# A change to a kernel

A Trainium2 kernel in raw Bass. Each change is traced through the code before it is run; then its result is given, and at the end why.

## The inputs

From the reference program:

~~~python
kernel_name = 'mk_cond_resid_d2_seqx_r2_7f5997'
_drawn_inputs = setup_inputs
def setup_inputs(seed: int=0):
    np.random.seed(seed)
    _w = jnp.asarray
    def _rec_inputs():
        import jax
        import jax.numpy as jnp
        _rk = jax.random.key(seed)
        x = -0.000125 + 0.9999 * jax.random.normal(jax.random.fold_in(_rk, 1), (8, 512, 512), jnp.float32)
        _lenS = 512 - jax.random.randint(jax.random.fold_in(_rk, 7), (8,), 0, max(1, 512 // 4) + 1, jnp.int32)
        _lenS2 = 512 - jax.random.randint(jax.random.fold_in(_rk, 8), (8,), 0, max(1, 512 // 4) + 1, jnp.int32)
        cond_1024 = 0.00513981 + 1.0024 * jax.random.normal(jax.random.fold_in(_rk, 11), (8, 512), jnp.float32)
        return (x, cond_1024)
    x, cond_1024 = _rec_inputs()
    def _L0_cond_setup():
        import jax, jax.numpy as jnp
        import numpy as np
        IN_FEATURES = 512
        OUT_FEATURES = 512
        BATCH = 32
        SEQ = 512
        EPS = 1e-08
        key = jax.random.key(seed)
        k1, k2, k3 = jax.random.split(key, 3)
        Efou = jax.random.normal(k1, (BATCH, SEQ, IN_FEATURES), dtype=jnp.float32)
        y = jax.random.normal(k2, (BATCH, IN_FEATURES), dtype=jnp.float32)
        weight = jax.random.normal(k3, (IN_FEATURES, OUT_FEATURES), dtype=jnp.float32)
        return {'Efou': Efou, 'y': y, 'weight': weight}
    _L0_cond_all = _L0_cond_setup()
    _L0_cond_in = {k: v for k, v in _L0_cond_all.items() if k in ('weight',)}
    del _L0_cond_all
    def _L1_cond_setup():
        import jax, jax.numpy as jnp
        import numpy as np
        EPS = 1e-08
        key = jax.random.key(seed)
        ks = jax.random.split(key, 8)
        B, S, D, H = (8, 1024, 512, 512)
        scale = 1.0 / np.sqrt(D)
        return {'input_seq': jax.random.normal(ks[0], (B, S, D), dtype=jnp.float32), 'initial_hidden': jax.random.normal(ks[1], (B, H), dtype=jnp.float32), 'W_f': jax.random.normal(ks[2], (H, D), dtype=jnp.float32) * scale, 'b_f': jnp.zeros((H,), dtype=jnp.float32), 'W_i': jax.random.normal(ks[3], (H, D), dtype=jnp.float32) * scale, 'b_i': jnp.zeros((H,), dtype=jnp.float32), 'W_h': jax.random.normal(ks[4], (H, D), dtype=jnp.float32) * scale, 'b_h': jnp.zeros((H,), dtype=jnp.float32)}
    _L1_cond_all = _L1_cond_setup()
    _L1_cond_in = {k: v for k, v in _L1_cond_all.items() if k in ('W_f', 'b_f', 'W_i', 'b_i', 'W_h', 'b_h')}
    del _L1_cond_all
    return {'x': x, 'cond_1024': cond_1024, 'L0_cond_weight': _L0_cond_in['weight'], 'L1_cond_W_f': _L1_cond_in['W_f'], 'L1_cond_b_f': _L1_cond_in['b_f'], 'L1_cond_W_i': _L1_cond_in['W_i'], 'L1_cond_b_i': _L1_cond_in['b_i'], 'L1_cond_W_h': _L1_cond_in['W_h'], 'L1_cond_b_h': _L1_cond_in['b_h']}
def setup_inputs(seed=0):
    import zlib
    import numpy as np
    out = dict(_drawn_inputs(seed))
    spreads = {'L1_cond_b_f': (0.0, 0.8), 'L1_cond_b_i': (0.0, 0.8), 'L1_cond_b_h': (0.0, 0.8)}
    factors = {'L1_cond_W_f': 6.228, 'L1_cond_W_i': 7.557, 'L1_cond_W_h': 4.47}
    for name, (base, spread) in spreads.items():
        noise = np.random.default_rng([zlib.crc32(name.encode()), seed]).standard_normal(out[name].shape)
        drawn = base * np.exp(spread * noise) if base else spread * noise
        out[name] = jnp.asarray(drawn.astype(out[name].dtype))
    for name, factor in factors.items():
        out[name] = (out[name] * factor).astype(out[name].dtype)
    return out
~~~

## The kernel

This version passes the check below. Lines that stand in the diff are not repeated here, as marked.

~~~python
from contextlib import ExitStack
import numpy as np
import concourse.bass as bass
from concourse import mybir
F32 = mybir.dt.float32
F32R = mybir.dt.float32r
ALU = mybir.AluOpType
ACT = mybir.ActivationFunctionType
P = 128
B, S, D = 8, 512, 512
KT = D // P
TU = 2
UNITS = B * KT // TU
GATES = 3
LAYER_EPS = 1e-8
GATE_EPS = 1e-8
Y_SCALE = float(np.float32(1.0) / np.sqrt(np.float32(D)))
LN_EXP_SET = "natural_log_exp_and_others"
def build(nc, x_d, y_d, bias_d, w_d, out_d):
    with ExitStack() as ctx:
        def sbuf(name, shape, dt=F32):
            return ctx.enter_context(nc.sbuf_tensor(name, shape, dt))
        def bank(name):
            return ctx.enter_context(nc.psum_tensor(name, [P, S], F32))
        def sem(name):
            return ctx.enter_context(nc.semaphore(name))
        w_hi = [sbuf(f"w_hi{m}", [P, KT, D], F32R) for m in range(1 + GATES)]
        w_lo = [sbuf(f"w_lo{m}", [P, KT, D], F32R) for m in range(1 + GATES)]
        y = sbuf("y", [P, KT, B])
# ... lines 30 to 35 stand in the diff
        demod = sbuf("demod", [P, KT, B])
        x_in = [sbuf(f"x_in{p}", [P, KT, S]) for p in range(2)]
        xs_hi = [sbuf(f"xs_hi{p}", [P, KT, S], F32R) for p in range(2)]
        xs_lo = [sbuf(f"xs_lo{p}", [P, KT, S], F32R) for p in range(2)]
        x1 = [sbuf(f"x1_{p}", [P, KT, S]) for p in range(2)]
        x1_hi = [sbuf(f"x1_hi{p}", [P, KT, S], F32R) for p in range(2)]
        x1_lo = [sbuf(f"x1_lo{p}", [P, KT, S], F32R) for p in range(2)]
        work = sbuf("work", [P, 2, 5, TU, S])
        forget = [work[:, p, 0] for p in range(2)]
        value = [work[:, p, 1] for p in range(2)]
# ... lines 46 to 65 stand in the diff
        w_hi_done = sem("w_hi_done")
        w_lo_done = sem("w_lo_done")
        xs_hi_done = sem("xs_hi_done")
        xs_lo_done = sem("xs_lo_done")
        layer0_mm = sem("layer0_mm")
        x1_done = sem("x1_done")
        x1_hi_done = sem("x1_hi_done")
        x1_lo_done = sem("x1_lo_done")
        gate_mm = [sem(f"gate_mm{g}") for g in range(GATES)]
        sig_f_done = sem("sig_f_done")
        sig_i_done = sem("sig_i_done")
        gsum_done = sem("gsum_done")
        cand_done = sem("cand_done")
        ln_done = sem("ln_done")
        seed_done = sem("seed_done")
        newton_done = sem("newton_done")
        recip_done = sem("recip_done")
        fnorm_done = sem("fnorm_done")
        info_done = sem("info_done")
        ret_done = sem("ret_done")
        suffix_done = sem("suffix_done")
# ... lines 87 to 186 stand in the diff
            def split_w(m):
                act.wait_ge(w_loaded[m], 16)
                act.activation(w_hi[m][:], stage[m], ACT.Copy).then_inc(w_hi_done, 1)
            def sigmoids(b, ht, v):
                n = KT * b + ht
                for g, (dst, done) in enumerate(((forget[v], sig_f_done), (value[v], sig_i_done))):
                    act.wait_ge(gate_mm[g], n + 1)
                    act.activation(dst[:, ht % TU, :], gate_ps[g][ht % 2][:], ACT.Sigmoid,
                                   bias=bias[:, g, ht:ht + 1]).then_inc(done, 1)
            def recip_seed(u, v):
                act.preload_act_table_set(LN_EXP_SET)
                act.wait_ge(gsum_done, TU * u + TU)
                act.activation(seed[v], gsum[v], ACT.Ln).then_inc(ln_done, 1)
                act.wait_ge(ln_done, u + 1)
# ... lines 201 to 276 stand in the diff
                dve.wait_ge(x1_hi_done, KT * b + ht + 1)
                dve.tensor_tensor(x1_lo[q][:, ht, :], x1[q][:, ht, :], x1_hi[q][:, ht, :].bitcast(F32),
                                  ALU.subtract).then_inc(x1_lo_done, 1)
            def gate_sum(b, ht, v):
                t = ht % TU
# ... lines 282 to 302 stand in the diff
                dve.wait_ge(ret_done, u + 1)
                for t in range(TU):
                    dve.tensor_tensor_scan(forget[v][:, t, ::-1], ret[v][:, t, ::-1],
                                           ret[v][:, t, ::-1], 1.0, ALU.mult, ALU.bypass)\
                        .then_inc(suffix_done, 1)
            def scaled_info(u, v):
# ... lines 309 to 430 stand in the diff
    from concourse.bass_utils import run_bass_kernel_spmd
    def tiled(a):
        return np.asarray(a).reshape(KT, P, -1).transpose(1, 0, 2)
    arrays = {
        "x": np.ascontiguousarray(np.asarray(x).reshape(B, S, KT, P).transpose(0, 3, 2, 1)),
        "y": np.ascontiguousarray(tiled(np.asarray(cond_1024).T)),
        "bias": np.ascontiguousarray(np.stack(
            [np.asarray(v).reshape(KT, P).T for v in (L1_cond_b_f, L1_cond_b_i, L1_cond_b_h)], axis=1)),
        "w": np.ascontiguousarray(np.stack(
            [tiled(L0_cond_weight)] + [tiled(np.asarray(w).T) for w in (L1_cond_W_f, L1_cond_W_i, L1_cond_W_h)])),
    }
    nc = bacc.Bacc("TRN2", target_bir_lowering=False, num_devices=1)
    aps = {n: nc.dram_tensor("in_" + n, a.shape, F32, kind="ExternalInput").ap() for n, a in arrays.items()}
    out = nc.dram_tensor("out", (B, P, KT, S), F32, kind="ExternalOutput").ap()
    build(nc, aps["x"], aps["y"], aps["bias"], aps["w"], out)
    r = run_bass_kernel_spmd(nc, [{"in_" + n: a for n, a in arrays.items()}], core_ids=[0])
    return np.ascontiguousarray(r.results[0]["out"].transpose(0, 3, 2, 1)).reshape(B, S, D)
~~~

## The check

Each version is built for the chip and then run in the instruction-level simulator with its race detector on. The run must end, and the outputs must be finite and agree with the reference within bounds. A version can fail by a data race, a semaphore race, a deadlock, NaN or inf, wrong values, a read of memory that it has not written, or a refusal by the build. The simulator fills memory that was never written with NaN and refuses most reads of bytes that still belong to an earlier tile.

## Change 1, to the kernel above

~~~diff
--- before.py
+++ after.py
@@ -30,6 +30,7 @@
         bias = sbuf("bias", [P, GATES, KT])
         ys = sbuf("ys", [P, KT, B])
         ys_sq = sbuf("ys_sq", [P, KT, B])
+        ys_sq_parts = sbuf("ys_sq_parts", [P, KT, 2, B], F32R)
         demod_sum = sbuf("demod_sum", [P, KT, B])
         demod_root = sbuf("demod_root", [P, KT, B])
         demod_seed = sbuf("demod_seed", [P, KT, B])
@@ -46,20 +47,28 @@
         gsum = [work[:, p, 2] for p in range(2)]
         seed = [work[:, p, 3] for p in range(2)]
         ret = [work[:, p, 4] for p in range(2)]
-        stage = [x1[0][:], work[:, 0, 0:4].rearrange("p a t s -> p (a t) s")[:, 0:4],
-                 work[:, 0, 0:4].rearrange("p a t s -> p (a t) s")[:, 4:8],
-                 work[:, 1, 0:4].rearrange("p a t s -> p (a t) s")[:, 0:4]]
-        w0_sq = x1[1]
+        even, odd = (work[:, p, 0:4].rearrange("p a t s -> p (a t) s") for p in range(2))
+        stage = [x1[0][:], even[:, 0:KT], even[:, KT:2 * KT], odd[:, 0:KT]]
+        w0_sq, w0_sq_hi, w0_sq_lo = x1[1], x1_hi[1], x1_lo[1]
         layer0_ps = [bank(f"layer0_ps{i}") for i in range(2)]
         gate_ps = [[bank(f"gate_ps{g}_{i}") for i in range(2)] for g in range(GATES)]
-        demod_ps = layer0_ps[1]
+        demod_ps = gate_ps[2][0]
+        early_ps = {(0, 0): layer0_ps[0], (0, 1): layer0_ps[1], (0, 2): gate_ps[0][0],
+                    (0, 3): gate_ps[1][0], (1, 0): gate_ps[0][1], (1, 1): gate_ps[1][1]}
+        late_cand_ps = [gate_ps[2][0], gate_ps[2][1], layer0_ps[0], layer0_ps[1]]
         y_loaded = sem("y_loaded")
         bias_loaded = sem("bias_loaded")
+        w0_loaded = [sem(f"w0_loaded{kt}") for kt in range(KT)]
         w_loaded = [sem(f"w_loaded{m}") for m in range(1 + GATES)]
+        x0_loaded = [sem(f"x0_loaded{kt}") for kt in range(KT)]
         x_loaded = [sem(f"x_loaded{p}") for p in range(2)]
         out_stored = [sem(f"out_stored{p}") for p in range(2)]
+        tail_stored = sem("tail_stored")
         ys_done = sem("ys_done")
+        w0_hi_done = sem("w0_hi_done")
+        w0_lo_done = sem("w0_lo_done")
         w0_sq_done = sem("w0_sq_done")
+        w0_sq_lo_done = sem("w0_sq_lo_done")
         demod_mm = sem("demod_mm")
         demod_step = sem("demod_step")
         root_done = sem("root_done")
@@ -87,100 +96,146 @@
         scaled_done = sem("scaled_done")
         prefix_done = sem("prefix_done")
         cumsum_done = sem("cumsum_done")
-        hidden_done = sem("hidden_done")
-        out_done = sem("out_done")
+        prefix_added = sem("prefix_added")
+        cumsum_added = sem("cumsum_added")
+        tail_prefix_added = [sem(f"tail_prefix_added{h}") for h in range(2)]
+        tail_scale_done = sem("tail_scale_done")
+        tail_scaled_done = sem("tail_scaled_done")
+        tail_cumsum_done = sem("tail_cumsum_done")
+        tail_out_done = sem("tail_out_done")
         UNIT_ORDER = [[("gates", 0), ("layer0", 0), ("gates", 1), ("layer0", 1)],
                       [("gates", 2), ("layer0", 2), ("layer0", 3), ("gates", 3)]]
+        FIRST_ORDER = [[("gates", 0), ("gates", 1)], UNIT_ORDER[1]]
+        TAIL_ORDER = [[("gates", 0), ("gates", 1)], [("gates", 2), ("gates", 3)]]
+        LAST = B - 1
         block = ctx.enter_context(nc.Block())
         @block.sync
         def _(sp):
-            def load_x(b, q):
-                sp.dma_start(x_in[q][:], x_d[b]).then_inc(x_loaded[q], 16)
             def reload_x(b, q):
                 sp.wait_ge(x1_done, KT * (b - 2) + KT)
-                load_x(b, q)
+                sp.dma_start(x_in[q][:], x_d[b]).then_inc(x_loaded[q], 16)
             def store(u, b, q, h):
-                sp.wait_ge(out_done, u + 1)
+                sp.wait_ge(cumsum_added, 16 * (u + 1))
                 sp.dma_start(out_d[b, :, TU * h:TU * h + TU, :],
                              x1[q][:, TU * h:TU * h + TU, :]).then_inc(out_stored[h], 16)
-            sp.dma_start(y[:], y_d).then_inc(y_loaded, 16)
-            sp.dma_start(stage[0], w_d[0]).then_inc(w_loaded[0], 16)
-            load_x(0, 0)
+            for kt in range(KT):
+                sp.dma_start(stage[0][:, kt, :], w_d[0, :, kt, :]).then_inc(w0_loaded[kt], 16)
+            sp.dma_start(x_in[1][:], x_d[1]).then_inc(x_loaded[1], 16)
             for m in (1, 2, 3):
                 sp.dma_start(stage[m], w_d[m]).then_inc(w_loaded[m], 16)
             sp.dma_start(bias[:], bias_d).then_inc(bias_loaded, 16)
-            load_x(1, 1)
             reload_x(2, 0)
             with sp.Fori(0, 2) as j:
                 for q in range(2):
                     for h in range(2):
                         store(4 * j + 2 * q + h, 2 * j + q, q, h)
                     reload_x(2 * j + 3 + q, 1 - q)
-            for b in range(4, B):
+            for b in range(4, LAST):
                 for h in range(2):
                     store(2 * b + h, b, b % 2, h)
                 if b == 4:
                     reload_x(7, 1)
+            for ht in range(KT):
+                sp.wait_ge(tail_out_done, ht + 1)
+                sp.dma_start(out_d[LAST, :, ht, :], x1[LAST % 2][:, ht, :]).then_inc(tail_stored, 16)
             for h in range(2):
-                sp.wait_ge(out_stored[h], 16 * B)
+                sp.wait_ge(out_stored[h], 16 * LAST)
+            sp.wait_ge(tail_stored, 16 * KT)
+        @block.gpsimd
+        def _(pool):
+            def add(addend, done, u, q, h):
+                pool.dma_start(x1[q][:, TU * h:TU * h + TU, :], addend, accum_op=ALU.add)\
+                    .then_inc(done, 16)
+            def hidden(u, q, h):
+                pool.wait_ge(prefix_done, TU * u + TU)
+                add(ret[h], prefix_added, u, q, h)
+                pool.wait_ge(cumsum_done, TU * u + TU)
+                pool.wait_ge(prefix_added, 16 * (u + 1))
+                add(value[h], cumsum_added, u, q, h)
+            for u in range(UNITS - 2):
+                hidden(u, u // 2 % 2, u % 2)
+            for k in range(2):
+                pool.wait_ge(prefix_done, TU * (14 + k) + TU)
+                add(ret[k], tail_prefix_added[k], 14 + k, 1, k)
         @block.tensor
         def _(pe):
-            def split_product(ps, m, ht, x_hi, x_lo, ready, base):
+            def product(ps, m, ht, kt, x_hi, x_lo):
                 cols = slice(ht * P, ht * P + P)
+                pe.matmul(ps[:], w_hi[m][:, kt, cols], x_hi[:, kt, :], start=kt == 0, stop=False)
+                pe.matmul(ps[:], w_lo[m][:, kt, cols], x_hi[:, kt, :], start=False, stop=False)
+                return pe.matmul(ps[:], w_hi[m][:, kt, cols], x_lo[:, kt, :], start=False,
+                                 stop=kt == KT - 1)
+            def layer0(b, q, ht, ps=None):
+                n = KT * b + ht
+                if ps is None:
+                    ps = layer0_ps[ht % 2]
+                    pe.wait_ge(x1_done, n - 1)
                 for kt in range(KT):
-                    if ready is not None:
-                        pe.wait_ge(ready, base + kt + 1)
-                    pe.matmul(ps[:], w_hi[m][:, kt, cols], x_hi[:, kt, :], start=kt == 0, stop=False)
-                    pe.matmul(ps[:], w_lo[m][:, kt, cols], x_hi[:, kt, :], start=False, stop=False)
-                    last = pe.matmul(ps[:], w_hi[m][:, kt, cols], x_lo[:, kt, :], start=False,
-                                     stop=kt == KT - 1)
-                return last
-            def layer0(b, q, ht, first):
-                n = KT * b + ht
-                if not first or ht >= 2:
-                    pe.wait_ge(x1_done, n - 1)
-                split_product(layer0_ps[ht % 2], 0, ht, xs_hi[q], xs_lo[q],
-                              xs_lo_done if ht == 0 else None, KT * b).then_inc(layer0_mm, 1)
+                    if ht == 0:
+                        pe.wait_ge(xs_lo_done, KT * b + kt + 1)
+                    last = product(ps, 0, ht, kt, xs_hi[q], xs_lo[q])
+                last.then_inc(layer0_mm, 1)
+            def gate(g, b, q, ht, ps):
+                for kt in range(KT):
+                    if ht == 0 and g == 0:
+                        pe.wait_ge(x1_lo_done, KT * b + kt + 1)
+                    last = product(ps, 1 + g, ht, kt, x1_hi[q], x1_lo[q])
+                last.then_inc(gate_mm[g], 1)
+            def bank_read(g, n):
+                pe.wait_ge((sig_f_done, sig_i_done, cand_done)[g], n - 1)
             def gates(b, q, ht, first):
-                n = KT * b + ht
                 for g in range(GATES):
                     if first and ht == 0:
-                        pe.wait_ge(w_lo_done, 2 + g)
-                    if not first or ht >= 2:
-                        pe.wait_ge((sig_f_done, sig_i_done, cand_done)[g], n - 1)
-                    split_product(gate_ps[g][ht % 2], 1 + g, ht, x1_hi[q], x1_lo[q],
-                                  x1_lo_done if ht == 0 and g == 0 else None, KT * b)\
-                        .then_inc(gate_mm[g], 1)
-            def phase(b, q, first=False, last=False):
+                        pe.wait_ge(w_lo_done, 1 + g)
+                    if first and ht < 2:
+                        pe.wait_ge(x1_done, KT + 2 * ht)
+                    else:
+                        bank_read(g, KT * b + ht)
+                    gate(g, b, q, ht, gate_ps[g][ht % 2])
+            def phase(b, q, order=UNIT_ORDER, first=False):
                 for h in range(2):
-                    for what, ht in UNIT_ORDER[h]:
+                    for what, ht in order[h]:
                         if what == "gates":
                             gates(b, q, ht, first)
-                        elif not last:
-                            layer0(b + 1, 1 - q, ht, False)
-            pe.wait_ge(ys_done, 2)
-            pe.wait_ge(w0_sq_done, 1)
-            for ht in range(KT):
+                        else:
+                            layer0(b + 1, 1 - q, ht)
+            for kt in range(KT):
+                pe.wait_ge(w0_lo_done, kt + 1)
+                pe.wait_ge(xs_lo_done, kt + 1)
+                for ht in range(KT):
+                    last = product(early_ps[0, ht], 0, ht, kt, xs_hi[0], xs_lo[0])
+                    if kt == KT - 1:
+                        last.then_inc(layer0_mm, 1)
+            pe.wait_ge(ys_done, 4)
+            pe.wait_ge(w0_sq_lo_done, 1)
+            for ht in range(KT):
+                cols = slice(ht * P, ht * P + P)
+                c = 2 * B * ht
                 for kt in range(KT):
-                    last = pe.matmul(demod_ps[:, ht * B:ht * B + B], w0_sq[:, kt, ht * P:ht * P + P],
-                                     ys_sq[:, kt, :], start=kt == 0, stop=kt == KT - 1)
+                    pe.matmul(demod_ps[:, c:c + 2 * B], w0_sq_hi[:, kt, cols],
+                              ys_sq_parts[:, kt].rearrange("p a b -> p (a b)"), start=kt == 0, stop=False)
+                    last = pe.matmul(demod_ps[:, c:c + B], w0_sq_lo[:, kt, cols],
+                                     ys_sq_parts[:, kt, 0, :], start=False, stop=kt == KT - 1)
             last.then_inc(demod_mm, 1)
-            pe.wait_ge(w_lo_done, 1)
-            for ht in range(KT):
-                if ht == 1:
-                    pe.wait_ge(demod_step, 1)
-                layer0(0, 0, ht, True)
-            phase(0, 0, first=True)
+            for ht in range(2):
+                layer0(1, 1, ht, early_ps[1, ht])
+            phase(0, 0, FIRST_ORDER, first=True)
             with pe.Fori(0, 3) as j:
                 phase(2 * j + 1, 1)
                 phase(2 * j + 2, 0)
-            phase(B - 1, 1, last=True)
+            for ht in range(KT):
+                for g in range(2):
+                    bank_read(g, KT * LAST + ht)
+                    gate(g, LAST, LAST % 2, ht, gate_ps[g][ht % 2])
+            for ht in range(KT):
+                if ht < 2:
+                    bank_read(2, KT * LAST + ht)
+                gate(2, LAST, LAST % 2, ht, late_cand_ps[ht])
         @block.scalar
         def _(act):
-            def split_x(b, q):
-                for kt in range(KT):
-                    act.activation(xs_hi[q][:, kt, :], x_in[q][:, kt, :], ACT.Copy,
-                                   scale=ys[:, kt, bass.ds(b, 1)]).then_inc(xs_hi_done, 1)
+            def split_x_tile(b, q, kt):
+                act.activation(xs_hi[q][:, kt, :], x_in[q][:, kt, :], ACT.Copy,
+                               scale=ys[:, kt, bass.ds(b, 1)]).then_inc(xs_hi_done, 1)
             def split_x1(b, q, ht):
                 act.wait_ge(x1_done, KT * b + ht + 1)
                 act.activation(x1_hi[q][:, ht, :], x1[q][:, ht, :], ACT.Copy).then_inc(x1_hi_done, 1)
@@ -201,76 +256,79 @@
                 act.activation(seed[v], seed[v], ACT.Exp, scale=-1.0).then_inc(seed_done, 1)
             def retention(u, v):
                 act.wait_ge(fnorm_done, u + 1)
-                act.activation(ret[v], forget[v], ACT.Copy, bias=GATE_EPS, scale=-1.0)\
-                    .then_inc(ret_done, 1)
-            def step(u, b, q, h, load_next, split=None, has_front=True, has_layer0=True, free=True):
-                v = (2 * q + h + 1) % 2
+                act.activation(ret[v], forget[v], ACT.Copy, bias=GATE_EPS).then_inc(ret_done, 1)
+            def step(u, b, q, h, split=None, order=UNIT_ORDER, has_layer0=True, free=True):
+                v = 1 - h
                 if split is not None:
-                    sb, sq, index = split
-                    act.wait_ge(x_loaded[sq], 16 * (index + 1))
+                    sb, sq, loads = split
+                    act.wait_ge(x_loaded[sq], 16 * loads)
                     act.wait_ge(layer0_mm, KT * (sb - 2) + KT)
-                    split_x(sb, sq)
+                    for kt in range(KT):
+                        split_x_tile(sb, sq, kt)
                 recip_seed(u, v)
-                if not has_front:
-                    retention(u, v)
-                    return
                 if free:
-                    act.wait_ge(out_done, u)
-                for k, (what, ht) in enumerate(UNIT_ORDER[h]):
+                    act.wait_ge(cumsum_added, 16 * u)
+                for k, (what, ht) in enumerate(order[h]):
                     if what == "gates":
-                        sigmoids(b, ht, 1 - v)
+                        sigmoids(b, ht, h)
                     elif has_layer0:
                         split_x1(b + 1, 1 - q, ht)
                     if k == 0:
                         retention(u, v)
-            act.wait_ge(w_loaded[0], 16)
+            act.dma_start(y[:], y_d).then_inc(y_loaded, 16)
+            for kt in range(KT):
+                act.dma_start(x_in[0][:, kt, :], x_d[0, :, kt, :]).then_inc(x0_loaded[kt], 16)
+            act.preload_act_table_set("sqrt_and_others")
+            for kt in range(KT):
+                act.wait_ge(w0_loaded[kt], 16)
+                act.activation(w_hi[0][:, kt, :], stage[0][:, kt, :], ACT.Copy).then_inc(w0_hi_done, 1)
+                if kt == 0:
+                    act.wait_ge(ys_done, 1)
+                act.wait_ge(x0_loaded[kt], 16)
+                split_x_tile(0, 0, kt)
             act.activation(w0_sq[:], stage[0], ACT.Square).then_inc(w0_sq_done, 1)
-            split_w(0)
-            act.wait_ge(ys_done, 1)
-            act.wait_ge(x_loaded[0], 16)
-            split_x(0, 0)
-            act.wait_ge(demod_step, 1)
+            act.wait_ge(w0_sq_done, 1)
+            act.activation(w0_sq_hi[:], w0_sq[:], ACT.Copy).then_inc(w0_sq_done, 1)
+            act.wait_ge(x_loaded[1], 16)
+            for kt in range(KT):
+                split_x_tile(1, 1, kt)
+            split_w(1)
+            act.wait_ge(demod_step, 2)
             act.activation(demod_root[:], demod_sum[:], ACT.Sqrt).then_inc(root_done, 1)
-            split_w(1)
-            split_x1(0, 0, 0)
-            split_x1(0, 0, 1)
             split_w(2)
-            split_x1(0, 0, 2)
-            split_x1(0, 0, 3)
+            for ht in range(KT):
+                split_x1(0, 0, ht)
             split_w(3)
-            act.wait_ge(x_loaded[1], 16)
-            split_x(1, 1)
+            for ht in range(2):
+                split_x1(1, 1, ht)
             act.wait_ge(bias_loaded, 16)
-            for what, ht in UNIT_ORDER[0]:
-                if what == "gates":
-                    sigmoids(0, ht, 0)
-                else:
-                    split_x1(1, 1, ht)
-            step(0, 0, 0, 1, False, free=False)
+            for ht in range(2):
+                sigmoids(0, ht, 0)
+            step(0, 0, 0, 1, free=False)
             with act.Fori(0, 3) as j:
                 for k in range(1, 5):
-                    u = 4 * j + k
                     front = k + 1
-                    split = (2 * j + (k - 1) // 2 + 2, (k - 1) // 2 % 2, j + 1) if k % 2 else None
-                    step(u, 2 * j + front // 2, front // 2 % 2, front % 2, False, split)
-            step(13, 7, 1, 0, False, has_layer0=False)
-            step(14, 7, 1, 1, False, has_layer0=False)
-            step(15, None, 1, 0, False, has_front=False)
+                    q = (k - 1) // 2
+                    split = (2 * j + q + 2, q, j + 1 + q) if k % 2 else None
+                    step(4 * j + k, 2 * j + front // 2, front // 2 % 2, front % 2, split)
+            for u in (13, 14):
+                step(u, LAST, 1, u - 13, order=TAIL_ORDER, has_layer0=False)
+            recip_seed(15, 1)
+            retention(15, 1)
         @block.vector
         def _(dve):
-            def split_x(b, q):
-                for kt in range(KT):
-                    dve.wait_ge(xs_hi_done, KT * b + kt + 1)
-                    dve.scalar_tensor_tensor(xs_lo[q][:, kt, :], x_in[q][:, kt, :],
-                                             ys[:, kt, bass.ds(b, 1)], xs_hi[q][:, kt, :].bitcast(F32),
-                                             ALU.mult, ALU.subtract).then_inc(xs_lo_done, 1)
+            def split_x_tile(b, q, kt):
+                dve.wait_ge(xs_hi_done, KT * b + kt + 1)
+                dve.scalar_tensor_tensor(xs_lo[q][:, kt, :], x_in[q][:, kt, :],
+                                         ys[:, kt, bass.ds(b, 1)], xs_hi[q][:, kt, :].bitcast(F32),
+                                         ALU.mult, ALU.subtract).then_inc(xs_lo_done, 1)
             def split_w(m):
-                dve.wait_ge(w_hi_done, m + 1)
+                dve.wait_ge(w_hi_done, m)
                 dve.tensor_tensor(w_lo[m][:], stage[m], w_hi[m][:].bitcast(F32), ALU.subtract)\
                     .then_inc(w_lo_done, 1)
-            def residual0(b, q, ht):
+            def residual0(b, q, ht, ps=None):
                 dve.wait_ge(layer0_mm, KT * b + ht + 1)
-                dve.scalar_tensor_tensor(x1[q][:, ht, :], layer0_ps[ht % 2][:],
+                dve.scalar_tensor_tensor(x1[q][:, ht, :], (ps or layer0_ps[ht % 2])[:],
                                          demod[:, ht, bass.ds(b, 1)], x_in[q][:, ht, :],
                                          ALU.mult, ALU.add).then_inc(x1_done, 1)
             def split_x1(b, q, ht):
@@ -282,21 +340,22 @@
                 dve.wait_ge(sig_i_done, KT * b + ht + 1)
                 dve.scalar_tensor_tensor(gsum[v][:, t, :], forget[v][:, t, :], GATE_EPS,
                                          value[v][:, t, :], ALU.add, ALU.add).then_inc(gsum_done, 1)
-            def candidate(b, ht, v):
+            def candidate(b, ht, v, ps):
                 t = ht % TU
                 dve.wait_ge(gate_mm[2], KT * b + ht + 1)
                 dve.wait_ge(gsum_done, KT * b + ht + 1)
-                dve.scalar_tensor_tensor(value[v][:, t, :], gate_ps[2][ht % 2][:],
-                                         bias[:, 2, ht:ht + 1], value[v][:, t, :],
-                                         ALU.add, ALU.mult).then_inc(cand_done, 1)
+                dve.scalar_tensor_tensor(value[v][:, t, :], ps[:], bias[:, 2, ht:ht + 1],
+                                         value[v][:, t, :], ALU.add, ALU.mult).then_inc(cand_done, 1)
             def norms(u, v):
                 dve.wait_ge(seed_done, u + 1)
-                dve.tensor_tensor(gsum[v], gsum[v], seed[v], ALU.mult).then_inc(newton_done, 1)
+                dve.scalar_tensor_tensor(gsum[v], gsum[v], -1.0, seed[v], ALU.mult, ALU.mult)\
+                    .then_inc(newton_done, 1)
                 dve.wait_ge(newton_done, u + 1)
-                dve.scalar_tensor_tensor(gsum[v], gsum[v], 2.0, seed[v], ALU.subtract, ALU.mult)\
+                dve.scalar_tensor_tensor(gsum[v], gsum[v], 2.0, seed[v], ALU.add, ALU.mult)\
                     .then_inc(recip_done, 1)
                 dve.wait_ge(recip_done, u + 1)
                 dve.tensor_tensor(forget[v], forget[v], gsum[v], ALU.mult).then_inc(fnorm_done, 1)
+            def new_info(u, v):
                 dve.wait_ge(cand_done, TU * u + TU)
                 dve.tensor_tensor(value[v], value[v], gsum[v], ALU.mult).then_inc(info_done, 1)
             def suffix_products(u, v):
@@ -309,122 +368,131 @@
                 dve.wait_ge(info_done, u + 1)
                 dve.wait_ge(suffix_done, TU * u + TU)
                 dve.tensor_tensor(value[v], value[v], forget[v], ALU.mult).then_inc(scaled_done, 1)
-            def prefix_products(u, v, b, h):
+            def prefix_products(u, v, b):
+                dve.wait_ge(suffix_done, TU * u + TU)
                 for t in range(TU):
                     dve.tensor_tensor_scan(ret[v][:, t, :], ret[v][:, t, :], ret[v][:, t, :],
-                                           y[:, TU * h + t, bass.ds(b, 1)], ALU.mult, ALU.bypass)\
+                                           y[:, TU * v + t, bass.ds(b, 1)], ALU.mult, ALU.bypass)\
                         .then_inc(prefix_done, 1)
-            def cumsums(u, v):
+            def cumsum(v, t, done):
+                dve.tensor_tensor_scan(value[v][:, t, :], value[v][:, t, :], value[v][:, t, :], 0.0,
+                                       ALU.add, ALU.bypass).then_inc(done, 1)
+            def step(u, b, q, h, bu, split=None, stored=None, order=UNIT_ORDER):
+                v = 1 - h
+                if split is not None:
+                    for kt in range(KT):
+                        split_x_tile(*split, kt)
+                norms(u, v)
+                new_info(u, v)
+                def gate_tile(ht):
+                    gate_sum(b, ht, h)
+                    if b is not LAST:
+                        candidate(b, ht, h, gate_ps[2][ht % 2])
+                front = order[h]
+                gate_tile(front[0][1])
+                suffix_products(u, v)
+                if b is not LAST:
+                    if stored is not None:
+                        dve.wait_ge(out_stored[h], 16 * stored)
+                    residual0(b + 1, 1 - q, front[1][1])
+                scaled_info(u, v)
+                if b is not LAST:
+                    split_x1(b + 1, 1 - q, front[1][1])
+                prefix_products(u, v, bu)
+                if front[2:3] == [("layer0", 3)]:
+                    residual0(b + 1, 1 - q, 3)
                 dve.wait_ge(scaled_done, u + 1)
                 for t in range(TU):
-                    dve.tensor_tensor_scan(value[v][:, t, :], value[v][:, t, :], value[v][:, t, :], 0.0,
-                                           ALU.add, ALU.bypass).then_inc(cumsum_done, 1)
-            def hidden(u, v):
-                dve.wait_ge(prefix_done, TU * u + TU)
-                dve.wait_ge(cumsum_done, TU * u + TU)
-                dve.tensor_tensor(ret[v], ret[v], value[v], ALU.subtract).then_inc(hidden_done, 1)
-            def output(u, v, q, h):
-                dve.wait_ge(hidden_done, u + 1)
-                part = x1[q][:, TU * h:TU * h + TU, :]
-                dve.tensor_tensor(part, part, ret[v], ALU.add).then_inc(out_done, 1)
-            def step(u, b, q, h, bu, split=None, stored=None, has_layer0=True):
-                v = (h + 1) % 2
-                w = 1 - v
-                hu = v
-                qu = q if h else 1 - q
-                if split is not None:
-                    split_x(*split)
-                norms(u, v)
-                front = UNIT_ORDER[h]
-                def take(k):
-                    what, ht = front[k]
+                    cumsum(v, t, cumsum_done)
+                for what, ht in front[1:] if len(front) == 2 else front[2:]:
                     if what == "gates":
-                        gate_sum(b, ht, w)
-                        candidate(b, ht, w)
-                    elif has_layer0:
-                        if k == 1 and stored is not None:
-                            dve.wait_ge(out_stored[v ^ 1], 16 * stored)
-                        residual0(b + 1, 1 - q, ht)
-                        if k == 1:
-                            return ht
+                        gate_tile(ht)
+                    else:
+                        if ht != 3:
+                            residual0(b + 1, 1 - q, ht)
                         split_x1(b + 1, 1 - q, ht)
-                    return None
-                take(0)
-                suffix_products(u, v)
-                take(1)
-                scaled_info(u, v)
-                if has_layer0:
-                    split_x1(b + 1, 1 - q, front[1][1])
-                prefix_products(u, v, bu, hu)
-                cumsums(u, v)
-                if front[2][0] == "layer0":
-                    take(2)
-                    hidden(u, v)
-                    output(u, v, qu, hu)
-                else:
-                    hidden(u, v)
-                    output(u, v, qu, hu)
-                    take(2)
-                take(3)
             dve.wait_ge(y_loaded, 16)
             dve.tensor_scalar(ys[:], y[:], Y_SCALE, None, ALU.mult).then_inc(ys_done, 1)
             dve.wait_ge(ys_done, 1)
             dve.tensor_tensor(ys_sq[:], ys[:], ys[:], ALU.mult).then_inc(ys_done, 1)
-            split_w(0)
-            split_x(0, 0)
-            flat = [t[:].rearrange("p k b -> p (k b)")
-                    for t in (demod_sum, demod_root, demod_seed, demod)]
-            total, root, first, d = flat
+            dve.wait_ge(ys_done, 2)
+            dve.tensor_copy(ys_sq_parts[:, :, 0, :], ys_sq[:]).then_inc(ys_done, 1)
+            dve.wait_ge(ys_done, 3)
+            dve.tensor_tensor(ys_sq_parts[:, :, 1, :], ys_sq[:], ys_sq_parts[:, :, 0, :].bitcast(F32),
+                              ALU.subtract).then_inc(ys_done, 1)
+            for kt in range(KT):
+                dve.wait_ge(w0_hi_done, kt + 1)
+                dve.tensor_tensor(w_lo[0][:, kt, :], stage[0][:, kt, :], w_hi[0][:, kt, :].bitcast(F32),
+                                  ALU.subtract).then_inc(w0_lo_done, 1)
+                split_x_tile(0, 0, kt)
+            dve.wait_ge(w0_sq_done, 2)
+            dve.tensor_tensor(w0_sq_lo[:], w0_sq[:], w0_sq_hi[:].bitcast(F32), ALU.subtract)\
+                .then_inc(w0_sq_lo_done, 1)
+            for kt in range(KT):
+                split_x_tile(1, 1, kt)
+            sums = demod_ps[:, 0:2 * B * KT].rearrange("p (k a b) -> p k a b", a=2, b=B)
+            total, root, inverse, d = demod_sum[:], demod_root[:], demod_seed[:], demod[:]
             dve.wait_ge(demod_mm, 1)
-            dve.tensor_scalar(total, demod_ps[:, 0:KT * B], LAYER_EPS, None, ALU.add)\
-                .then_inc(demod_step, 1)
+            dve.tensor_scalar(total, sums[:, :, 0, :], LAYER_EPS, None, ALU.add).then_inc(demod_step, 1)
+            dve.wait_ge(demod_step, 1)
+            dve.tensor_tensor(total, sums[:, :, 1, :], total, ALU.add).then_inc(demod_step, 1)
             dve.wait_ge(root_done, 1)
-            dve.reciprocal(first, root).then_inc(demod_step, 1)
-            dve.wait_ge(demod_step, 2)
-            dve.tensor_tensor(d, total, first, ALU.mult).then_inc(demod_step, 1)
+            dve.reciprocal(inverse, root).then_inc(demod_step, 1)
             dve.wait_ge(demod_step, 3)
-            dve.tensor_tensor(d, d, first, ALU.mult).then_inc(demod_step, 1)
+            dve.tensor_tensor(d, total, inverse, ALU.mult).then_inc(demod_step, 1)
             dve.wait_ge(demod_step, 4)
+            dve.tensor_tensor(d, d, inverse, ALU.mult).then_inc(demod_step, 1)
+            dve.wait_ge(demod_step, 5)
             dve.tensor_scalar(d, d, -0.5, 1.5, ALU.mult, ALU.add).then_inc(demod_step, 1)
-            dve.wait_ge(demod_step, 5)
-            dve.tensor_tensor(d, d, first, ALU.mult).then_inc(demod_step, 1)
             dve.wait_ge(demod_step, 6)
-            residual0(0, 0, 0)
-            residual0(0, 0, 1)
+            dve.tensor_tensor(d, d, inverse, ALU.mult).then_inc(demod_step, 1)
+            dve.wait_ge(demod_step, 7)
+            for ht in range(KT):
+                residual0(0, 0, ht, early_ps[0, ht])
+                if ht:
+                    split_x1(0, 0, ht - 1)
+            split_x1(0, 0, KT - 1)
             split_w(1)
-            split_x1(0, 0, 0)
-            residual0(0, 0, 2)
-            split_x1(0, 0, 1)
-            residual0(0, 0, 3)
             split_w(2)
-            split_x1(0, 0, 2)
-            split_x1(0, 0, 3)
+            for ht in range(2):
+                residual0(1, 1, ht, early_ps[1, ht])
             split_w(3)
-            split_x(1, 1)
+            for ht in range(2):
+                split_x1(1, 1, ht)
             dve.wait_ge(bias_loaded, 16)
-            for what, ht in UNIT_ORDER[0]:
-                if what == "gates":
-                    gate_sum(0, ht, 0)
-                    candidate(0, ht, 0)
-                else:
-                    residual0(1, 1, ht)
-                    split_x1(1, 1, ht)
-            step(0, 0, 0, 1, 0)
+            for ht in range(2):
+                gate_sum(0, ht, 0)
+                candidate(0, ht, 0, gate_ps[2][ht % 2])
+            step(0, 0, 0, 1, 0, order=FIRST_ORDER)
             with dve.Fori(0, 3) as j:
                 for k in range(1, 5):
                     front = k + 1
-                    split = (2 * j + (k - 1) // 2 + 2, (k - 1) // 2 % 2) if k % 2 else None
+                    split = (2 * j + (k - 1) // 2 + 2, (k - 1) // 2) if k % 2 else None
                     step(4 * j + k, 2 * j + front // 2, front // 2 % 2, front % 2, 2 * j + k // 2,
                          split, 2 * j + (k - 1) // 2 + 1)
-            step(13, 7, 1, 0, 6, has_layer0=False)
-            step(14, 7, 1, 1, 7, has_layer0=False)
-            norms(15, 1)
-            suffix_products(15, 1)
-            scaled_info(15, 1)
-            prefix_products(15, 1, 7, 1)
-            cumsums(15, 1)
-            hidden(15, 1)
-            output(15, 1, 1, 1)
+            step(13, LAST, 1, 0, LAST - 1, order=TAIL_ORDER)
+            for u, v in ((14, 0), (15, 1)):
+                norms(u, v)
+                if u == 14:
+                    for ht in (2, 3):
+                        gate_sum(LAST, ht, 1)
+                suffix_products(u, v)
+                prefix_products(u, v, LAST)
+                dve.wait_ge(suffix_done, TU * u + TU)
+                dve.tensor_tensor(gsum[v], gsum[v], forget[v], ALU.mult).then_inc(tail_scale_done, 1)
+            for ht in range(KT):
+                v, t = divmod(ht, TU)
+                part = value[v][:, t, :]
+                candidate(LAST, ht, v, late_cand_ps[ht])
+                dve.wait_ge(tail_scale_done, v + 1)
+                dve.wait_ge(cand_done, KT * LAST + ht + 1)
+                dve.tensor_tensor(part, part, gsum[v][:, t, :], ALU.mult).then_inc(tail_scaled_done, 1)
+                dve.wait_ge(tail_scaled_done, ht + 1)
+                cumsum(v, t, tail_cumsum_done)
+                dve.wait_ge(tail_cumsum_done, ht + 1)
+                dve.wait_ge(tail_prefix_added[v], 16)
+                dve.tensor_tensor(x1[1][:, ht, :], x1[1][:, ht, :], part, ALU.add)\
+                    .then_inc(tail_out_done, 1)
 def kernel(x, cond_1024, L0_cond_weight, L1_cond_W_f, L1_cond_b_f, L1_cond_W_i, L1_cond_b_i,
            L1_cond_W_h, L1_cond_b_h):
     import concourse.bacc as bacc
~~~

### Trace

1. Hunks in order.
- H1: new SBUF `ys_sq_parts` [P,4,2,8] F32R.
- H2: `stage` rewritten; `w0_sq_hi/lo` alias `x1_hi[1]`/`x1_lo[1]`; `demod_ps` moves to `gate_ps[2][0]`; `early_ps` and `late_cand_ps` reuse banks; per-kt load semaphores.
- H3: `hidden_done`/`out_done` replaced by `prefix_added`, `cumsum_added`, tail semaphores; new SP loads and stores; new Pool accumulate DMAs into `x1`; new PE start-up and tail; split demod matmuls.
- H4: ACT `step` waits `cumsum_added >= 16*u`; sign of `retention`; new prologue and tail.
- H5: `candidate` takes `ps`; Newton signs; `new_info`.
- H6: DVE `step`, prologue and tail rewritten.

2. Load counts. `x_loaded[0]` now counts batches 2,4,6, and `x_loaded[1]` counts batches 1,3,5,7. ACT `loads = j+1+q`: j=0 gives batch 2 at 16 and batch 3 at 32; j=2 gives batch 6 at 48 and batch 7 at 64. These agree. `w_hi_done`/`w_lo_done` count m=1..3, matched by DVE `w_hi_done >= m` and PE `w_lo_done >= 1+g`.

3. Legality. The Trainium skill ("DMA: Bandwidth & Descriptors") ties accumulating DMAs to GpSimd, which is where `add` runs, F32 to F32 in SBUF. Each new DVE op has at most one PSUM input. The demod outputs are 16 and 8 fp32 columns. Whether the builder accepts these F32R matmul shapes is not printed, so a refusal stays a residual risk.

4. Demod. Groups on `demod_ps` run one after another at columns 0, 16, 32, 48. Each `start=True` clears written-bits only after the previous group has finished, and the data stay. hi·hi + lo·hi lands in part 0, hi·lo in part 1, and DVE adds both plus `LAYER_EPS`. PE next writes `gate_ps[2][0]` after `x1_done >= KT`, which follows `demod_step >= 7`.

5. Early banks. `gates(0, ht=0)` overwrites `gate_ps[0][0]` and `gate_ps[1][0]` after `x1_done >= 4`, the four batch-0 residuals. ht=1 waits `x1_done >= 6`, covering `early_ps[1,0]` and `[1,1]`. `layer0(1,1,2)` waits `x1_done >= 5`, so `layer0_ps[0]` has been read.

6. Aliases. `residual0(0,0,0)` overwrites `stage[0]`. Its ACT readers precede `w0_sq_done`, which chains through `w0_sq_lo_done`, `demod_mm` and `demod_step`. `x1[1]` and `x1_hi/lo[1]` are rewritten after the same chain. The first sigmoid into `stage[1]` waits `gate_mm[0]`, behind `w_lo_done >= 1`. The sigmoid into `value[0]` (`stage[1]` rows 2-3) is behind that as well. `gsum[0]` and `seed[0]` overlay `stage[2]`, and `gate_sum` waits `sig_i_done`, behind `w_lo_done >= 2`. `forget[1]` overlays `stage[3]`. In ACT `step(0)`, `recip_seed` first waits `gsum_done >= 2`; the second `gate_sum` follows `candidate(0,0)` on DVE, which waited `gate_mm[2]`, behind `w_lo_done >= 3`. No gap found here.

7. Order mismatch at step 0? ACT uses `UNIT_ORDER[1]`, and `FIRST_ORDER[1]` is the same list. PE emits gates 0,1,2, layer0 2,3, gates 3, consistent with both.

8. Signs. Before, `gsum` became −1/g and `ret` = −forget·(−r) + eps. Now (−g·s + 2)·s = +1/g, `ret` = forget·r + eps, and `value` is positive, so x1 + prefix + cumsum equals the old x1 + (prefix − (−cumsum)). The tail multiplies `gsum` by the suffix products, then by the candidate: the same product.

9. Pool semaphores in the loop. Can two DMAs be in flight on `prefix_added`? For unit u Pool waits `prefix_added >= 16(u+1)` before the `value` add, and prefix(u+1) is issued later. At most one is in flight. For `cumsum_added`, add(u+1) needs `cumsum_done >= 2u+4`. DVE `cumsum(u+1)` sits in DVE step u+1, after `gate_tile(front[0])`, which needs sigmoids from ACT step u+1, issued after `cumsum_added >= 16(u+1)`. So add(u) has landed before add(u+1) is issued, for u=0 through 12. SP's wait at 16(u+1) is exact.

10. Buffer reuse in the loop. ACT step u overwrites `forget[h]`, `value[h]` (unit u+1) after `cumsum_added >= 16u`, which covers unit u−1's DMA read of the same parity. `retention(u)` writes `ret[v]`, read by prefix(u−2), which is covered by the same wait. Pool adds into `x1[q]` need the ACT/DVE `split_x1` reads done. These precede the gate matmuls through `x1_lo_done`: g=0, ht=0 waits all four kt, and the sigmoids follow.

11. Residual against stores. DVE step 1: b=1, h=0, `out_stored[0] >= 16` (unit 0, batch 0 half 0) precedes `residual0(2,0,0)`. Step 2: `stored=1`, h=1, unit 1. Step 12 (j=2, k=4): `stored = 4+1+1 = 6`, h=1, store of batch 5 half 1 (unit 11), the sixth on that semaphore, then `residual0(7,1,2)`. No cycle: store(u−1) itself waits only for Pool's adds of unit u−1, and the `reload_x` waits ahead of it on SP need only DVE residuals issued before step u.

12. Tail PSUM. PE g=0,1 for ht 0..3 wait sigmoid counts 27..30. Candidate ht=0 waits `cand_done >= 27`, ht=1 waits 28, both batch 6. ht=2,3 write `layer0_ps[0]`, `[1]` with no wait of their own. Their last readers are `residual0(7,·,2)` and `(7,·,3)`, and PE already waited `x1_lo_done >= 32` at the batch-7 first gate, which follows `x1_done >= 32`. That closes the bank reuse. `cand_done` runs 28 + ht + 1, matching the tail wait.

13. Tail SBUF. ACT step 13 waits 208 (unit 12) and then writes `value[0]`; step 14 waits 224 (unit 13) and then writes `value[1]`. `retention(14,0)` follows 224. `retention(15,1)` overwrites `ret[1]`, read by prefix(13), which landed before `cumsum_added` reached 224. DVE `gate_sum(7,2..3,1)` writes `gsum[1]`, last read in step 13 by `norms` and `new_info`; `scaled_info(13)` waited `info_done`. `recip_seed(15)` waits `gsum_done >= 32`, reached inside u=14. The ACT chain fnorm 15, `retention(14)`, `ret_done` 15 has no cycle, since the sigmoids for ht 2,3 need only PE g=0,1, and ht=3 follows `retention(14)`. DVE, however, runs `norms(14)`, then `gate_sum(7,3)`, needing sigmoid 3; ACT reaches it after `fnorm_done >= 15`, which `norms(14)` gives.

14. Tail adds. The Pool add into `x1[1]` half k has its own semaphore, and the DVE add waits `tail_prefix_added[v] >= 16`. The earlier contents (batch 5) were stored before the batch-7 residuals. The four tail stores share `tail_stored`, which is waited only at the full 64. `out_stored[h]` ends at 7×16 = 112, which equals `16 * LAST`.

15. New wait in `prefix_products`: `suffix_done >= 2u+2` orders the in-place `ret` scan after the suffix reads. The bodies of `gate_sum` and `suffix_products` are partly left out.

16. Weighing. No count, sign, bank or cycle fault was found in the printed lines. The riskiest new access is ACT overwriting `value[h]` and `ret[v]` while Pool's accumulate DMA reads them, closed by `act.wait_ge(cumsum_added, 16 * u)`, which also keeps one DMA in flight on that semaphore. A race missed in the long chains, or a build refusal on F32R, remains possible. The forecast is a pass.

Verdict before the run: it passes the check (chance of passing: 66 in 100).

### Result

The version passed the check.

## Why change 1 passed

A near version deadlocked:

~~~text
DeadlockException: Deadlock detected!
simulate(): machine quiescent with 19 timeline(s) still parked — deadlock:
  core 0 I-1518: parked on SemWait { wait: SyncWait { sync_type: semaphore, id: 140, ant_name: Some("gsum_done"), wait_mode: sem_ge_imm, wait_value: Some(30), wait_reg: None }, receive_overhead_ns: 8 }
  core 0 I-157: parked on SemWait { wait: SyncWait { sync_type: semaphore, id: 158, ant_name: Some("tail_out_done"), wait_mode: sem_ge_imm, wait_value: Some(1), wait_reg: None }, receive_overhead_ns: 0 }
[cut]
~~~

From that version to this one:

~~~diff
--- before.py
+++ after.py
@@ -99,4 +99,5 @@
         prefix_added = sem("prefix_added")
         cumsum_added = sem("cumsum_added")
+        tail_prefix_added = [sem(f"tail_prefix_added{h}") for h in range(2)]
         tail_scale_done = sem("tail_scale_done")
         tail_scaled_done = sem("tail_scaled_done")
@@ -152,12 +153,9 @@
                 pool.wait_ge(prefix_added, 16 * (u + 1))
                 add(value[h], cumsum_added, u, q, h)
-            with pool.Fori(0, 3) as j:
-                for k in range(4):
-                    hidden(4 * j + k, k // 2, k % 2)
-            for k in range(2):
-                hidden(12 + k, 0, k)
+            for u in range(UNITS - 2):
+                hidden(u, u // 2 % 2, u % 2)
             for k in range(2):
                 pool.wait_ge(prefix_done, TU * (14 + k) + TU)
-                add(ret[k], prefix_added, 14 + k, 1, k)
+                add(ret[k], tail_prefix_added[k], 14 + k, 1, k)
         @block.tensor
         def _(pe):
@@ -407,5 +405,5 @@
                 for t in range(TU):
                     cumsum(v, t, cumsum_done)
-                for what, ht in front[2:]:
+                for what, ht in front[1:] if len(front) == 2 else front[2:]:
                     if what == "gates":
                         gate_tile(ht)
@@ -493,5 +491,5 @@
                 cumsum(v, t, tail_cumsum_done)
                 dve.wait_ge(tail_cumsum_done, ht + 1)
-                dve.wait_ge(prefix_added, 16 * (2 * LAST + v + 1))
+                dve.wait_ge(tail_prefix_added[v], 16)
                 dve.tensor_tensor(x1[1][:, ht, :], x1[1][:, ht, :], part, ALU.add)\
                     .then_inc(tail_out_done, 1)
~~~

The tightest place is DVE `step(13, LAST, 1, 0, LAST - 1, order=TAIL_ORDER)`, the only DVE step whose `front` has two entries: `("gates", 0)` and `("gates", 1)`. The rule comes from the code: every count waited on needs that many increments issued. `gsum_done` gains one per `gate_sum`. The prologue gives 2, step 0 brings it to 4, the twelve loop steps to 28, and `gate_tile(front[0][1])` in step 13 to 29. The 30th comes only from `for what, ht in front[1:] if len(front) == 2 else front[2:]`, which runs `gate_tile(1)`. ACT's `recip_seed(14, 0)` waits `gsum_done >= TU * u + TU` = 30.

The near version looped over `front[2:]`, which is empty for two entries, so the count stopped at 29. The message shows I-1518 parked on `gsum_done` at 30. The next `gate_sum` calls stand after `norms(14, 0)`, which waits `seed_done >= 15`, an increment ACT gives only after that wait: a cycle. The tail never ran, so I-157 sits on `tail_out_done` at 1, the value SP's first tail store waits for. In the kernel before the change, the DVE step took all four `UNIT_ORDER` entries through `take(0)` to `take(3)`, so both gate tiles were summed.

The trace in hindsight. The forecast was right. A sentence in step 15 is false. Steps 9, 10 and 13 closed the new accumulate-DMA risks: one DMA in flight per semaphore, and overwrites behind `cumsum_added >= 16 * u`. No step counted `gsum_done` through DVE step 13 or named the `front[1:]` slice. Step 13 took "`gsum_done >= 32`, reached inside u=14" without the count to 30 that `recip_seed(14, 0)` needs, so step 16's finding of no count fault left the thinnest spot untested. Step 15 calls the bodies of `gate_sum` and `suffix_products` partly left out, but both are printed in full, in the listing and the diff together; its point on the `suffix_done` wait holds. Step 3's doubt on F32R matmul shapes is settled: the build accepted them. The simulator's race detector found no race in the long chains; a chip run is not run.

To carry over. When a change passes a shorter order list to a step function that slices it by position, run that call by hand and count each semaphore's increments up to the value the other engine waits for.
